# A change to a kernel

A Trainium2 kernel in raw Bass. Each change is traced through the code before it is run; then its result is given, and at the end why.

## The inputs

The reference program's inputs, by name, type and shape:

~~~text
x: float32 [64, 64, 256]
ctx_2048: float32 [64, 64, 256]
L0_ffn_w_r: float32 [256]
L0_ffn_b_r: float32 []
L0_ffn_w1: float32 [256, 1024]
L0_ffn_b1: float32 [1024]
L0_ffn_w2: float32 [1024, 256]
L0_ffn_b2: float32 [256]
L1_xattn_Wi: float32 [768, 16]
L1_xattn_bi: float32 [16]
L1_xattn_Wf: float32 [768, 16]
L1_xattn_bf: float32 [16]
L1_xattn_ln_scale: float32 [256]
L1_ffn_w1: float32 [1024, 256]
L1_ffn_b1: float32 [1024]
L1_ffn_ln_g: float32 [1024]
L1_ffn_ln_b: float32 [1024]
L1_ffn_w2: float32 [256, 1024]
L1_ffn_b2: float32 [256]
L2_xattn_Wq: float32 [256, 256]
L2_xattn_bq: float32 [256]
L2_xattn_Wk: float32 [256, 256]
L2_xattn_bk: float32 [256]
L2_xattn_Wv: float32 [256, 256]
L2_xattn_bv: float32 [256]
L2_xattn_Wo: float32 [256, 256]
L2_xattn_bo: float32 [256]
L2_ffn_w_gate: float32 [1024, 256]
L2_ffn_w_up: float32 [1024, 256]
L2_ffn_w_down: float32 [256, 1024]
L3_xattn_decay: float32 []
L3_xattn_W_in: float32 [256, 256]
L3_xattn_b_in: float32 [256]
L3_xattn_W_out: float32 [256, 256]
L3_xattn_b_out: float32 [256]
L3_xattn_gamma: float32 [256]
L3_xattn_beta: float32 [256]
L3_ffn_kernel: float32 [256, 256]
L3_ffn_bias: float32 [256]
~~~

## The kernel

This version passes the check below. Parts that the changes do not touch are left out, as marked.

~~~python
from contextlib import ExitStack
import numpy as np
import concourse.bass as bass
from concourse import mybir
ALU = mybir.AluOpType
ACT = mybir.ActivationFunctionType
AX = mybir.AxisListType
F32 = mybir.dt.float32
BF16 = mybir.dt.bfloat16
P = 128
B, L, D = 64, 64, 256
N = B * L
T = N // P
G = 4
NG = T // G
KC = D // P
FF = 4 * D
NH0, DH0 = 8, 8
BH = B * NH0
NH, DH = 16, 16
# ... lines 21 to 28 left out
    def sb(self, name, shape, dt=F32):
        return self.ctx.enter_context(self.nc.sbuf_tensor(f"{self.name}_{name}", shape, dt))
# ... lines 31 to 40 left out
    def __init__(self, engine, done, per, i=0):
        self.engine, self.done, self.per, self.i, self.n = engine, done, per, i, 0
# ... lines 43 to 50 left out
def spread(ap, dim, n):
    return ap.unsqueeze(dim).to_broadcast(list(ap.shape[:dim]) + [n] + list(ap.shape[dim:]))
def prepare(nc, io, X, CT, ident, zq, ck, ST, wsum):
    with ExitStack() as ctx:
# ... lines 55 to 75 left out
        ready = s.sem("ready")
# ... lines 77 to 94 left out
        with nc.Block() as block:
# ... lines 96 to 182 left out
            def _(act):
# ... lines 184 to 203 left out
                nc.scalar.activation(keep[:, 0:1], decay[:], ACT.Exp, scale=-1.0).then_inc(expd, 1)
# ... lines 205 to 244 left out
def row_attention(nc, io, X, CT, ident, identb, zq, ck, o_dram, r_dram):
    R = 9 * DH0
# ... lines 247 to 252 left out
    SCALE = float(DH0) ** -0.5
    RING = (0, 1, 2, 0, 1, 2, 1, 2)
    VALUES_AT = {(3, 1): (0, 0), (1, 1): (1, 1)}
    with ExitStack() as ctx:
# ... lines 257 to 262 left out
        rest = s.sb("rest", [P, 2, NH0, 2])
# ... lines 264 to 275 left out
        ready, ident_set = s.sem("ready"), s.sem("ident_set")
        ones_set, ones_in = s.sem("ones_set"), s.sem("ones_in")
        group_in = [s.sem(f"group_in{n}") for n in range(BUFS)]
        scores, maxed, pool_step, split, turned, row_out = (
            s.sem(x) for x in ("scores", "maxed", "pool_step", "split", "turned", "row_out"))
# ... lines 281 to 301 left out
        with nc.Block() as block:
            @block.sync
            def _(sp):
# ... lines 305 to 333 left out
                def back(row, par, written):
                    sp.wait_ge(r_out[par], written)
                    r = r_dram.rearrange("a w m -> (a w) m")[bass.ds(row, 16)]
                    sp.dma_start(den[:, par].rearrange("p u m -> p (u m)"), spread(r, 1, DH0)).then_inc(o_back[par], 16)
# ... lines 338 to 362 left out
                for buf in range(BUFS):
                    sp.dma_start(K9[R:RM, buf].rearrange("p h u m -> p (h u) m"), spread(ones[:], 1, 2 * NH0)).then_inc(
# ... lines 365 to 370 left out
            def _(pool):
# ... lines 372 to 386 left out
                def split_max(u, b):
# ... lines 388 to 396 left out
                    nc.gpsimd.tensor_tensor(p[:, 2], rest[:, 1], zero[:], ALU.add).then_inc(split, 1)
# ... lines 398 to 415 left out
            def _(pe):
# ... lines 417 to 432 left out
                def turn_max(n, k):
                    pe.wait_ge(split, n)
# ... lines 435 to 484 left out
            def _(act):
# ... lines 486 to 490 left out
                def exp(m, b, p):
# ... lines 492 to 494 left out
                    nc.scalar.activation(E[:, 2 * b + p // 2, 2 * (p % 2):2 * (p % 2) + 2], psT[:, p % 2], ACT.Exp,
                                         scale=SCALE).then_inc(exped, 1)
# ... lines 497 to 515 left out
            def _(dve):
                def slot(i, k):
                    n = i * 8 + k
                    if is_unit(n):
                        if past(n, 2):
                            dve.wait_ge(split, n - 1)
# ... lines 522 to 527 left out
                    if k % 4 == 3 and is_pair(i * 2 + c):
# ... lines 529 to 531 left out
                        nc.vector.reciprocal(inv[:, c % 2], inv[:, c % 2]).then_inc(inverted, 1)
# ... lines 533 to 552 left out
def is_group(g):
    return not isinstance(g, int) or 0 <= g < NG
# ... lines 555 to 592 left out
def selected_ffn(nc, io, X, ident):
    FC = FF // P
    SL = 2 * KEEP
    with ExitStack() as ctx:
# ... lines 597 to 606 left out
        sc = s.sb("sc", [P, 2, G])
        same = s.sb("same", [P, P])
        own = s.sb("own", [P, L])
        before = s.sb("before", [P, L])
        slot = s.sb("slot", [P, SL])
        diag = s.sb("diag", [P, G, L])
        work = s.sb("work", [P, 3, G, L])
# ... lines 614 to 626 left out
        w_in, ready = s.sem("w_in"), s.sem("ready")
# ... lines 628 to 632 left out
        with nc.Block() as block:
            @block.sync
            def _(sp):
# ... lines 636 to 639 left out
                sp.dma_start(b2[:], spread(io["L0_ffn_b2"], 0, P)).then_inc(w_in, 16)
                sp.dma_start(wr[:], spread(io["L0_ffn_w_r"], 0, P)).then_inc(w_in, 16)
                sp.dma_start(br[:], spread(io["L0_ffn_b_r"], 0, P)).then_inc(w_in, 16)
# ... lines 643 to 667 left out
            def _(dve):
                def front(g, w):
# ... lines 670 to 684 left out
                    R = psR[:, :, 0:L]
# ... lines 686 to 695 left out
                def back(g, w):
# ... lines 697 to 699 left out
                    nc.vector.tensor_tensor(OS[:], psO[:], spread(b2[:], 1, 2), ALU.add).then_inc(os_done, 1)
# ... lines 701 to 748 left out
                def step(g, w):
                    if is_group(g - 1):
                        gather_and_widen(g - 1, 1 - w)
                    if is_group(g):
                        front(g, w)
                    if is_group(g - 1):
                        narrow_and_scatter(g - 1)
# ... lines 756 to 780 left out
def turn_weights(nc, name, ident, matrices, loads=()):
    with ExitStack() as ctx:
        s = Scope(nc, ctx, name)
        M = len(matrices)
# ... lines 785 to 812 left out
class Heads:
# ... lines 814 to 890 left out
    def out(self):
        return self.psO[:, 0:NH * VW].rearrange("p (h d) -> p h d", d=VW)
def gated_attention(nc, io, X, CT, ident, identb, KX, VB, rows_dram):
    NG2 = 2 * NH
    GH = G * NH
    MX_ROW, A_ROW, ROWS = L, L + 3 * HC, L + 3 * HC + 6
    LOW = -3.0e38
    with ExitStack() as ctx:
        s = Scope(nc, ctx, "gatt")
        norm = Norm(nc, s, X)
        heads = Heads(nc, s, ident, KX, VB, 3, True)
# ... lines 902 to 908 stand in the diff
        Z = s.sb("Z", [P, G, D])
        V2 = s.sb("V2", [P, BG, D])
        gates = s.sb("gates", [P, G, NG2])
        fw = s.sb("fw", [P, 5, G, NH])
# ... lines 913 to 926 stand in the diff
         pair_steps, split_steps, split, rows_out, m_turned, m_taken, decayed, d_done, v_copied) = (s.sem(x) for x in (
             "w_in", "ready", "wc_steps", "kx_set", "v_in", "z_turned", "q_taken", "gated", "f_steps", "f_exp",
             "f_ln", "summed", "a_turned", "pair_steps", "split_steps", "split", "rows_out", "m_turned", "m_taken",
             "decayed", "d_done", "v_copied"))
        c_steps, v_steps, s_steps, e_done, sq_done, v_ln, r_done, scaled, x_done, const_set, og_set, g_taken, g_turned = (s.sem(x) for x in (
            "c_steps", "v_steps", "s_steps", "e_done", "sq_done", "v_ln", "r_done", "scaled", "x_done", "const_set", "og_set", "g_taken", "g_turned"))
        rows_in = [s.sem(f"rows_in{w}") for w in range(2)]
# ... lines 934 to 940 stand in the diff
            return 0 <= t < T
        def at(n):
            return n // G, n % G
        with nc.Block() as block:
            @block.sync
            def _(sp):
                with nc.allow_non_contiguous_dma(reason="16 gates for each feature"):
                    for part, W in enumerate((WZ, WC, WV_)):
                        for n, name in enumerate(("Wi", "Wf")):
                            sp.dma_start(W[:, :, n * NH:(n + 1) * NH],
                                         io["L1_xattn_" + name][part * D:(part + 1) * D, :].rearrange(
                                             "(k p) h -> p k h", p=P)).then_inc(w_in, 16)
                sp.dma_start(gbias[0:NH, :], spread(io["L1_xattn_bi"], 1, 1)).then_inc(w_in, 16)
                sp.dma_start(gbias[NH:NG2, :], spread(io["L1_xattn_bf"], 1, 1)).then_inc(w_in, 16)
                sp.dma_start(lscale[:], spread(io["L1_xattn_ln_scale"], 0, P)).then_inc(w_in, 16)
# ... lines 956 to 958 left out
                def rows_of_context(g):
                    for hp in range(2):
                        sp.dma_start(V2[hp * L:(hp + 1) * L], c_dram[:, g * BG:(g + 1) * BG, :]).then_inc(v_in, 16)
                def decay_rows(g):
                    w = g % 2
                    sp.wait_ge(split, g + 1)
                    if g > 1:
                        sp.wait_ge(rows_in[w], (g // 2) * ROWS_IN)
                    sp.dma_start(rows_dram[w].rearrange("n p h t -> h n p t"), parts[:]).then_inc(rows_out, 16)
# ... lines 968 to 973 stand in the diff
                                "(x h) t -> h x t", h=HC)).then_inc(rows_in[w], 16)
                    for u in range(2):
                        for_u = rows_dram[w, 0].rearrange("p h (u t) -> u p h t", u=2)[u]
                        sp.dma_start(R[A_ROW + 3 * u:A_ROW + 3 * u + 3, w].rearrange("p j c h t -> p (j c h) t"),
# ... lines 978 to 987 left out
                                heads.kx_in[half], 16)
                rows_of_context(0)
# ... lines 990 to 1000 stand in the diff
                gp = nc.gpsimd
                norm.constants(pool)
                norm.on_pool(pool, 0)
                step = Steps(pool, ready, READY)
# ... lines 1005 to 1011 left out
                step(gp.memset(rbase[:], 0.0))
                select(rbase[:], ALU.not_equal, 1.0, 0, 1, [[0, HC], [-1, L]])
                for p in range(3):
                    select(rbase[:], ALU.not_equal, 1.0, -MX_ROW - p * HC, 1, [[-1, HC], [0, L]])
                step(gp.memset(lbase[:], 0.0))
                select(lbase[0:L], ALU.is_ge, -BIG, 0, -1, [[0, 2], [1, L]])
                for p in range(3):
                    select(lbase[:], ALU.not_equal, 1.0, -A_ROW - p, 1, [[-3, 2], [0, L]])
# ... lines 1020 to 1022 left out
                def split_rows(g):
# ... lines 1024 to 1033 left out
                    gp.tensor_copy(parts[:, :, 2], rest[:, 1]).then_inc(split, 1)
# ... lines 1035 to 1040 left out
            def _(dve):
# ... lines 1042 to 1059 left out
                def running_maximum(g):
                    step = Steps(dve, pair_steps, PPER, g)
                    dve.wait_ge(a_turned, g + 1)
                    if g > 0:
                        dve.wait_ge(split, g)
# ... lines 1065 to 1071 left out
                def take_maximum(g):
                    dve.wait_ge(m_turned, g + 1)
                    v.tensor_copy(mx[:, g % 3].rearrange("p j h -> p (j h)"), psG[:, 0:GH]).then_inc(m_taken, 1)
                def weigh(t):
                    dve.wait_ge(d_done, t + 1)
                    for c in range(KC):
                        half = heads.PB[:, t % 2, c * HC:(c + 1) * HC, :]
                        dve.wait_ge(heads.half_scored if c == 0 else heads.scored, t + 1)
                        v.scalar_tensor_tensor(half, heads.psS[:, c].rearrange("p (h t) -> p h t", t=L),
                                               float(DH) ** -0.5, half, ALU.mult, ALU.mult).then_inc(heads.weighted, 1)
                def tail_centre(g):
                    step = Steps(dve, c_steps, CPER, g)
                    O = OG[:, g % 2, :, :, 0:DH]
                    dve.wait_ge(heads.o_taken, g * G + G)
                    step(v.tensor_tensor(tw[:, 0], mx[:, g % 3], cum[:, g % 3], ALU.add))
                    step(v.tensor_reduce(tw[:, 1], O, AX.X, ALU.add))
                    step(v.tensor_scalar(tw[:, 2], tw[:, 1], 1.0 / DH, None, ALU.mult))
                    if g > 1:
                        dve.wait_ge(x_done, g - 1)
                    step(v.tensor_tensor(cen[:, g % 2], O, spread(tw[:, 2], 3, DH), ALU.subtract))
                    step.end()
                def tail_below(g):
                    step = Steps(dve, v_steps, VPER, g)
                    dve.wait_ge(e_done, g + 1)
                    S = OG[:, g % 2, :, :, DH]
# ... lines 1097 to 1104 stand in the diff
                    dve.wait_ge(sq_done, g + 1)
# ... lines 1106 to 1121 stand in the diff
                    v.tensor_tensor(flat, flat, spread(lscale[:], 1, G), ALU.mult).then_inc(scaled, 1)
                    dve.wait_ge(scaled, g + 1)
                    xs = X[:, g * G:(g + 1) * G, :]
                    v.tensor_tensor(xs, xs, flat, ALU.add).then_inc(x_done, 1)
                norm.take_stats(dve, 0)
                v.memset(KX[:, 1], 0.0).then_inc(kx_set, 1)
# ... lines 1128 to 1161 stand in the diff
                            if is_group(g):
                                dve.wait_ge(z_turned, g * KC + KC)
                            norm.normalise(dve, g + 1, Z)
# ... lines 1165 to 1176 stand in the diff
                    if k == 0:
                        pe.wait_ge(norm.normed, g * G + G)
# ... lines 1179 to 1185 left out
                def gates_of(g):
# ... lines 1187 to 1191 left out
                    for n, (W, x) in enumerate([(WZ[:, k, :], heads.QT[:, g % 3, k, :]) for k in range(KC)]
                                               + [(WC[:, k, :], CT[:, k, of_c]) for k in range(KC)]):
                        mm = nc.tensor.matmul(psG[0:NG2, :], W, x, start=(n == 0), stop=(n == 2 * KC - 1))
                    mm.then_inc(gated, 1)
                def turn_gates(g):
                    pe.wait_ge(g_taken, g + 1)
                    for j in range(G):
                        mm = nc.tensor.transpose(psG[:, j * NG2:(j + 1) * NG2], GT[:, j * P:(j + 1) * P],
                                                 ident[0:NG2, 0:NG2])
                    mm.then_inc(g_turned, 1)
                def running_sums(g):
                    pe.wait_ge(f_steps, g * FPER + 4)
                    if g == 0:
                        pe.wait_ge(ready, READY)
                    nc.tensor.matmul(psG[:, 0:GH], tri[:], fw[:, 4].rearrange("p j h -> p (j h)"), start=True,
                                     stop=True).then_inc(summed, 1)
                def turn_a(g):
                    pe.wait_ge(f_steps, g * FPER + FPER)
                    nc.tensor.transpose(psG[0:GH, 0:P], a[:].rearrange("p j h -> p (j h)"), ident[:]).then_inc(
                        a_turned, 1)
                def turn_maximum(g):
                    pe.wait_ge(pair_steps, g * PPER + PPER - 1)
                    nc.tensor.transpose(psG[:, 0:GH], pair[:, 2], ident[0:GH, 0:GH]).then_inc(m_turned, 1)
                def decay(t):
# ... lines 1216 to 1219 left out
                    if t == 0:
                        pe.wait_ge(const_set, 2)
                    if t > 0:
                        pe.wait_ge(d_done, t)
                    for c in range(KC):
                        mm = nc.tensor.matmul(psA[:, c, :], LT[0:ROWS, w, j, c].rearrange("p u t -> p (u t)"),
                                              R[0:ROWS, w, j, c].rearrange("p h t -> p (h t)"), start=True, stop=True)
                    mm.then_inc(decayed, 1)
                turn_z(0, 0)
                turn_z(0, 1)
                gates_of(0)
# ... lines 1231 to 1237 stand in the diff
                        turn_gates(g)
                    if is_tile(t - 2):
# ... lines 1240 to 1245 left out
                    if is_tile(t - 1):
# ... lines 1247 to 1254 left out
                    if is_tile(t - 2):
                        tg, tj = at(t - 2)
                        if tj == 0:
                            pe.wait_ge(v_copied, tg * 2 + 2)
# ... lines 1259 to 1262 left out
            def _(act):
                sc = nc.scalar
                def query(g, k):
                    if k == 0 and g > 2:
                        act.wait_ge(heads.scored, (g - 2) * G)
                    act.wait_ge(z_turned, g * KC + k + 1)
# ... lines 1269 to 1274 stand in the diff
                def place_values(g):
                    act.wait_ge(v_in, g * 32 + 32)
                    if g == 0:
                        act.wait_ge(heads.set, 4)
                    if g > 1:
                        act.wait_ge(heads.valued, (g - 1) * G)
                    for hp in range(2):
                        rows = slice(hp * L, (hp + 1) * L)
                        sc.copy(VB[rows, g % 2, :, :, hp, 0:DH],
                                V2[rows].rearrange("p b (i h d) -> p b i h d", h=2, d=DH)[:, :, :, hp, :]).then_inc(
                                    v_copied, 1)
                def exp(t):
# ... lines 1287 to 1289 left out
                    sc.activation(heads.PB[:, t % 2].rearrange("p (c h) t -> p c (h t)", c=KC), psA[:], ACT.Exp).then_inc(
                        d_done, 1)
                def softplus(g):
                    act.wait_ge(f_steps, g * FPER + 2)
                    sc.activation(fw[:, 1], fw[:, 0], ACT.Exp).then_inc(f_exp, 1)
                def logarithms(g):
                    if is_group(g):
                        act.wait_ge(f_exp, g + 1)
                        if g == 0:
# ... lines 1299 to 1308 stand in the diff
                    if t == 0:
                        act.wait_ge(og_set, 1)
                    if j == 0 and g > 1:
                        act.wait_ge(v_steps, (g - 1) * VPER)
                    sc.copy(OG[:, g % 2, j], heads.out()).then_inc(heads.o_taken, 1)
                def tail(g):
                    act.wait_ge(c_steps, g * CPER + 1)
                    sc.activation(tw[:, 3], tw[:, 0], ACT.Exp, scale=-1.0).then_inc(e_done, 1)
                    act.wait_ge(c_steps, g * CPER + CPER)
                    sc.activation(OG[:, g % 2, :, :, 0:DH], cen[:, g % 2], ACT.Square).then_inc(sq_done, 1)
                query(0, 0)
                query(0, 1)
# ... lines 1321 to 1327 stand in the diff
                        tg, tj = at(t - 2)
                        heads.copy_turned(act, tg, tj)
                    if is_group(g + 1) and i == 3:
                        query(g + 1, 0)
                    if is_tile(t):
                        exp(t)
                    if is_group(g + 1) and i == 3:
# ... lines 1335 to 1348 stand in the diff
        s = Scope(nc, ctx, name)
        M = len(matrices)
        W = s.sb("W", [P, M, FF * D // P])
        R = s.sb("R", [P, M, FF * D // P], BF16)
# ... lines 1353 to 1361 left out
        with nc.Block() as block:
            @block.sync
            def _(sp):
                for m, (dram, WT, scale) in enumerate(matrices):
# ... lines 1366 to 1376 left out
            def _(dve):
                step = Steps(dve, steps, 4 * M)
                for m, (dram, WT, scale) in enumerate(matrices):
# ... lines 1380 to 1385 left out
                    nc.vector.tensor_scalar(R[:, m], W[:, m], -1.0, None, ALU.max).then_inc(ternary_done, 1)
# ... lines 1387 to 1417 left out
class Rounded:
    def __init__(self, nc, s, X, ident, rms_eps, floor):
# ... lines 1420 to 1436 left out
        self.set, self.rms_steps, self.r_done = s.sem("q_set"), s.sem("rms_steps"), s.sem("r_done")
# ... lines 1438 to 1443 left out
    def on_pool(self, pool, g):
        self.norm.on_pool(pool, g)
        if self.rms_eps:
# ... lines 1447 to 1452 left out
            gp.tensor_tensor(self.r[:], self.u[:, 2], n.mhalf[:], ALU.pow).then_inc(self.r_done, 1)
            step.end()
    def on_vector(self, dve, g, w, part):
# ... lines 1456 to 1460 left out
        if part == 2:
# ... lines 1462 to 1465 left out
            if self.rms_eps:
                dve.wait_ge(self.r_done, g + 1)
# ... lines 1468 to 1493 left out
class Down:
# ... lines 1495 to 1522 left out
    def power(self, pool, g):
        pool.wait_ge(self.steps, g * 6 + 1)
        self.nc.gpsimd.tensor_tensor(self.r[:], self.me[:], self.mhalf[:], ALU.pow).then_inc(self.r_done, 1)
# ... lines 1526 to 1535 left out
    def scales(self, dve, g, w):
        v = self.nc.vector
        step = Steps(dve, self.steps, 6, g)
        dve.wait_ge(self.squared, g * G + G)
        step(v.tensor_scalar(self.me[:], self.ms[:, w], 1.0 / FF, self.eps, ALU.mult, ALU.add))
        dve.wait_ge(self.r_done, g + 1)
# ... lines 1542 to 1549 left out
    def scale_and_round(self, act, g, j, Hj):
# ... lines 1551 to 1554 left out
        self.nc.scalar.activation(self.HM[:, j % 2], Hj, ACT.Identity, bias=self.magic[:, 0:1],
                                  scale=self.qs[:, j:j + 1]).then_inc(self.hm_done, 1)
# ... lines 1557 to 1590 left out
def normed_ffn(nc, io, X, ident, identb, bias_dram):
# ... lines 1592 to 1595 left out
    with ExitStack() as ctx:
# ... lines 1597 to 1615 left out
        rest = s.sb("rest", [P, 2, G])
# ... lines 1617 to 1634 left out
        ready, ident_set, small, b_split, b_out, b_in = (
            s.sem(x) for x in ("ready", "ident_set", "small", "b_split", "b_out", "b_in"))
        z_stats, z_pool, z_rstd, z_r, normed, z_steps, uw1_done, rounded = (
            s.sem(x) for x in ("z_stats", "z_pool", "z_rstd", "z_r", "normed", "z_steps", "uw1_done", "rounded"))
        z_turned, qt_done, split_steps, split, r_turned, r_done = (
            s.sem(x) for x in ("z_turned", "qt_done", "split_steps", "split", "r_turned", "r_done"))
# ... lines 1641 to 1645 left out
        def is_group(g):
            return 0 <= g < NG
# ... lines 1648 to 1660 left out
        with nc.Block() as block:
            @block.sync
            def _(sp):
# ... lines 1664 to 1666 left out
                for j in range(G):
                    sp.dma_start(B9[32 * j:32 * j + PAIRS], spread(bias_dram, 0, 3)).then_inc(b_in, 16)
            @block.gpsimd
            def _(pool):
# ... lines 1671 to 1692 left out
                def split_inverse(g):
# ... lines 1694 to 1703 left out
                    gp.tensor_tensor(p[:, 2], spread(rest[:, 1], 2, 3), zero[:], ALU.add).then_inc(split, 1)
# ... lines 1705 to 1713 left out
                def add_b2(c):
                    pool.wait_ge(x_done, c * G + G)
                    xs = X[:, c * G:c * G + G, :]
                    gp.tensor_tensor(xs, xs, spread(b2[:], 1, G), ALU.add).then_inc(b2_added, 1)
# ... lines 1718 to 1731 left out
            def _(dve):
                v = nc.vector
                def split_bias():
                    v.reciprocal(one_u1[:], u1[:]).then_inc(small, 1)
# ... lines 1736 to 1765 left out
                def z_scales(g):
# ... lines 1767 to 1772 left out
                    if g > 0:
                        dve.wait_ge(split, g)
                    v.reciprocal(zinv[:], unit[:]).then_inc(z_steps, 1)
# ... lines 1776 to 1813 left out
                def scales(c):
# ... lines 1815 to 1820 left out
                    v.reciprocal(hinv[:], hunit[:]).then_inc(h_steps, 1)
# ... lines 1822 to 1883 left out
            def _(pe):
# ... lines 1885 to 1894 left out
                def turn_inverse(g):
                    pe.wait_ge(split, g + 1)
# ... lines 1897 to 1899 left out
                def first(g, j):
# ... lines 1901 to 1910 left out
                    if j == 0:
                        pe.wait_ge(r_done, g + 1)
# ... lines 1913 to 1928 left out
                def product(c, j):
# ... lines 1930 to 1933 left out
                    if j == 0:
                        pe.wait_ge(r_done, min(c + 3, NG))
# ... lines 1936 to 1966 left out
            def _(act):
# ... lines 1968 to 1972 left out
                def copy_inverse(g):
                    act.wait_ge(r_turned, g + 1)
                    nc.scalar.copy(R9[:, g % 2, :], psR).then_inc(r_done, 1)
                def silu(g, j):
# ... lines 1977 to 1981 left out
                    nc.scalar.activation(H[:, g % 3, j], psH[:, j % 2], ACT.Silu,
                                         scale=uw1[:, g % 2, j:j + 1]).then_inc(silued, 1)
# ... lines 1984 to 1994 left out
                def scale_up(c, j):
                    if j == 0:
                        act.wait_ge(h_steps, c * 6 + 6)
                    nc.scalar.activation(H[:, c % 3, j], H[:, c % 3, j], ACT.Identity, bias=up_magic[:, 0:1],
                                         scale=hqs[:, j:j + 1]).then_inc(hm_done, 1)
# ... lines 2000 to 2036 left out
def softmax_attention(nc, io, X, CT, ident, KX, VB):
    V_AT = [[], [], [], [0, 1, 2], [3, 4, 5], [6, 7]]
    with ExitStack() as ctx:
# ... lines 2040 to 2063 left out
        with nc.Block() as block:
# ... lines 2065 to 2075 left out
            def _(pool):
                norm.constants(pool)
                def back(g, w):
                    pool.wait_ge(x_done, g * G + G)
                    xs = X[:, bass.ds(g * G, G), :]
                    nc.gpsimd.tensor_tensor(xs, xs, spread(bo[:], 1, G), ALU.add).then_inc(bo_added, 1)
                def step(g, w):
                    if is_group(g + 1):
                        norm.on_pool(pool, g + 1)
                    if is_group(g - 1):
                        back(g - 1, 1 - w)
# ... lines 2087 to 2112 left out
                def step(g, w):
                    bg = g - 1
                    for i in range(G + 2):
                        if is_group(bg) and 1 <= i < G:
                            max_and_shift(bg, i)
                        if is_group(g) and i == G + 1:
                            max_and_shift(g, 0)
                        if is_group(g):
                            for b in V_AT[i]:
                                values_of(g, w, b)
                        if is_group(bg) and 1 <= i <= G:
                            t = bg * G + i - 1
                            p = (i - 1) % 2
                            dve.wait_ge(heads.valued, t + 1)
                            v.reciprocal(rs[:, p], heads.out()[:, :, DH]).then_inc(inverted, 1)
                            dve.wait_ge(inverted, t + 1)
                            if later(bg, 1) or i > 2:
                                dve.wait_ge(ao_turned, t - 1)
                            v.tensor_tensor(AO[:, p], heads.out()[:, :, 0:DH], spread(rs[:, p], 2, DH),
                                            ALU.mult).then_inc(heads.o_taken, 1)
                        if is_group(bg) and i >= 2:
                            t = bg * G + i - 2
                            dve.wait_ge(projected, t + 1)
                            v.tensor_tensor(X[:, t, :], psF[:, 0:D], X[:, t, :], ALU.add).then_inc(x_done, 1)
                        if is_group(g + 1) and i == 1:
                            norm.take_stats(dve, g + 1)
                        if is_group(g + 1) and i == 3:
                            dve.wait_ge(used, g * 6 + 2)
                            norm.normalise(dve, g + 1, Z)
# ... lines 2142 to 2187 left out
                def step(g, w):
                    bg, bw = g - 1, 1 - w
                    if is_group(bg):
                        pe.wait_ge(v_taken, (bg + 1) * 2 * BG)
                    for i in range(G + 2):
                        if is_group(bg) and 1 <= i < G:
                            heads.scores(pe, bg, bw, i)
                        if is_group(g) and i == G + 1:
                            pe.wait_ge(taken, g * 6 + 4)
                            heads.scores(pe, g, w, 0)
                        if is_group(bg) and i >= 2:
                            turn_out(bg, i - 2)
                        if is_group(bg) and 1 <= i <= G:
                            heads.turn(pe, bg, i - 1)
                        if is_group(g):
                            if i == 0:
                                z_turned(g)
                            if i == 1:
                                project(g, 0, WQ, ZT)
                            if i == 2:
                                pe.wait_ge(c_in, g * 16 + 16)
                                project(g, 1, WK, CG)
                            for b in V_AT[i]:
                                values_of(g, b)
                        if is_group(bg) and 1 <= i <= G:
                            heads.values(pe, bg, bw, i - 1)
                        if is_group(bg) and i >= 2:
                            project_out(bg, i - 2)
                rounds(pe, step, NG)
            @block.scalar
            def _(act):
                SCALE = float(DH) ** -0.5
                def exp(g, i):
                    act.wait_ge(heads.s_taken, g * G + i + 1)
                    nc.scalar.activation(heads.PB[:, i % 2], heads.PB[:, i % 2], ACT.Exp,
                                         scale=SCALE).then_inc(heads.weighted, 1)
                def step(g, w):
                    bg = g - 1
                    for i in range(G + 2):
                        if is_group(bg) and i >= 2:
                            j = i - 2
                            t = bg * G + j
                            act.wait_ge(ao_turned, t + 1)
                            if later(bg, 1) or j > 1:
                                act.wait_ge(projected, t - 1)
                            nc.scalar.copy(AT[:, j % 2].rearrange("p c t -> p (c t)"), psF[:, 0:D]).then_inc(
                                at_done, 1)
                        if is_group(bg) and 1 <= i <= G:
                            heads.copy_turned(act, bg, i - 1)
                        if is_group(g) and i == 0:
                            for k in range(KC):
                                act.wait_ge(used, g * 6 + k + 1)
                                nc.scalar.copy(ZT[:, k, :], psG[:, k, :]).then_inc(taken, 1)
                        if is_group(g) and i == 1:
                            if later(g, 2):
                                act.wait_ge(heads.scored, g * G - G)
                            for e in range(KC):
                                act.wait_ge(used, g * 6 + 3 + e)
                                nc.scalar.activation(heads.QT[:, w, e, :], psG[:, e, :], ACT.Identity,
                                                     bias=bq[:, e:e + 1]).then_inc(taken, 1)
                        if is_group(g) and i == 2:
                            for half in range(2):
                                act.wait_ge(heads.kx_in[half], g * 256)
                            for e in range(KC):
                                act.wait_ge(used, g * 6 + 5 + e)
                                nc.scalar.activation(KT[:, e, :], psG[:, e, :], ACT.Identity,
                                                     bias=bk[:, e:e + 1]).then_inc(taken, 1)
                        if is_group(bg) and 1 <= i < G:
                            exp(bg, i)
                        if is_group(g) and i == G + 1:
                            exp(g, 0)
                rounds(act, step, NG)
def gated_ffn(nc, io, X, ident, identb, late, ST, wsum, sums):
# ... lines 2261 to 2263 left out
    with ExitStack() as ctx:
# ... lines 2265 to 2272 left out
        S = s.sb("S", [P, 2, HALF])
# ... lines 2274 to 2291 left out
        ready, ident_set, small = s.sem("ready"), s.sem("ident_set"), s.sem("small")
# ... lines 2293 to 2299 left out
        def is_group(g):
            return 0 <= g < NG
# ... lines 2302 to 2314 left out
        with nc.Block() as block:
# ... lines 2316 to 2544 left out
            def _(act):
# ... lines 2546 to 2549 left out
                def silu(g, j):
# ... lines 2551 to 2553 left out
                    for h in range(2):
# ... lines 2555 to 2557 left out
                        nc.scalar.activation(S[:, h, :], psG[:, h, :], ACT.Silu,
                                             scale=uwg[:, g % 2, j:j + 1]).then_inc(silued, 1)
# ... lines 2560 to 2568 left out
                def scale_up(c, j):
                    if j == 0:
                        act.wait_ge(h_steps, c * 6 + 6)
                    nc.scalar.activation(H[:, c % 2, j], H[:, c % 2, j], ACT.Identity, bias=up_magic[:, 0:1],
                                         scale=hqs[:, j:j + 1]).then_inc(hm_done, 1)
# ... lines 2574 to 2625 left out
def late_setups(nc, io, ident, identb, matrices, late, ST, wsum, sums):
    NB = 8
    with ExitStack() as ctx:
        s = Scope(nc, ctx, "setups")
        M = len(matrices)
        W = s.sb("W", [P, M, FF * D // P])
        R = s.sb("R", [P, M, FF * D // P], BF16)
# ... lines 2633 to 2793 left out
def final_stages(nc, io, X, ident, late, sums, out):
# ... lines 2795 to 2797 left out
    with ExitStack() as ctx:
# ... lines 2799 to 2813 left out
        ready, ident_set = s.sem("ready"), s.sem("ident_set")
# ... lines 2815 to 2823 left out
        def is_group(g):
            return 0 <= g < NG
        def group(g):
            return X[:, g * G:g * G + G, :]
        with nc.Block() as block:
# ... lines 2829 to 2994 left out
            def _(act):
                sc = nc.scalar
                def normalise_x(g):
# ... lines 2998 to 3000 left out
                    for j in range(G):
                        sc.activation(Y[:, g % 2, j], X[:, g * G + j, :], ACT.Identity, bias=shift[:, 0, 1, j:j + 1],
                                      scale=rstd[:, 0, j:j + 1]).then_inc(x_normed, 1)
                def normalise_z(g):
# ... lines 3005 to 3007 left out
                    for j in range(G):
                        sc.activation(Z[:, g % 2, j], X[:, g * G + j, :], ACT.Identity, bias=shift[:, 1, 1, j:j + 1],
                                      scale=rstd[:, 2, j:j + 1]).then_inc(z_normed, 1)
                def round_z(g):
                    act.wait_ge(z_steps, g * 3 + 3)
                    for j in range(G):
                        sc.activation(Z[:, g % 2, j], Z[:, g % 2, j], ACT.Identity, bias=low_magic[:, 0:1],
                                      scale=inv[:, j:j + 1]).then_inc(z_rounded, 1)
# ... lines 3016 to 3020 left out
                def round_v(g):
                    act.wait_ge(v_steps, g * 3 + 3)
                    for j in range(G):
                        sc.activation(V[:, j], V[:, j], ACT.Identity, bias=magic[:, 0:1],
                                      scale=vinv[:, j:j + 1]).then_inc(v_rounded, 1)
# ... lines 3026 to 3092 left out
~~~

## The check

Each version is built for the chip and then run in the instruction-level simulator with its race detector on. The run must end, and the outputs must be finite and agree with the reference within bounds. A version can fail by a data race, a semaphore race, a deadlock, NaN or inf, wrong values, a read of memory that it has not written, or a refusal by the build. The simulator fills memory that was never written with NaN and refuses most reads of bytes that still belong to an earlier tile.

## Change 1, to the kernel above

~~~diff
--- before.py
+++ after.py
@@ -902,7 +902,8 @@
         heads.s_taken = heads.weighted
         WZ, WC, WV_ = (s.sb(x, [P, KC, NG2]) for x in ("WZ", "WC", "WV"))
         gbias = s.sb("gbias", [NG2, 1])
-        GT = s.sb("GT", [NG2, G * P])
+        work = s.sb("work", [GH, G * P])
+        GT, rest = work[0:NG2], work[:].rearrange("p (n c t) -> p n c t", n=2, c=2)
         lscale = s.sb("lscale", [P, D])
         tri = s.sb("tri", [P, P])
         one = s.sb("one", [P, 1])
@@ -913,14 +914,13 @@
         cum, mx = s.sb("cum", [P, 3, G, NH]), s.sb("mx", [P, 3, G, NH])
         a = s.sb("a", [P, G, NH])
         pair = s.sb("pair", [GH, 3, P])
-        rest = s.sb("rest", [GH, 2, 2, P])
         parts = s.sb("parts", [GH, 2, 3, P], BF16)
         rbase, lbase = s.sb("rbase", [P, HC, L], BF16), s.sb("lbase", [P, 2, L], BF16)
         R = s.sb("R", [P, 2, G, KC, HC, L], BF16)
         LT = s.sb("LT", [P, 2, G, KC, 2, L], BF16)
         OG = s.sb("OG", [P, 2, G, NH, VW])
         cen = s.sb("cen", [P, 2, G, NH, DH])
-        tw = s.sb("tw", [P, 11, G, NH])
+        tw = s.sb("tw", [P, 14, G, NH])
         psA = s.ps("psA", [P, 2, HC * L])
         psG = s.ps("psG", [P, 512])
         (w_in, ready, wc_steps, kx_set, v_in, z_turned, q_taken, gated, f_steps, f_exp, f_ln, summed, a_turned,
@@ -934,7 +934,7 @@
         READY = 15
         FPER, PPER, CPER, VPER, SPER = 6, 4, 4, 9, 6
         ROWS_IN = 16 * 5
-        SLOTS = T + 15
+        SLOTS = T + 16
         def is_group(g):
             return 0 <= g < NG
         def is_tile(t):
@@ -968,6 +968,8 @@
                     sp.wait_ge(rows_out, g * 16 + 16)
                     if g > 1:
                         sp.wait_ge(decayed, (g - 1) * G)
+                    if g == 0:
+                        sp.wait_ge(const_set, 2)
                     for p in range(3):
                         sp.dma_start(LT[MX_ROW + p * HC:MX_ROW + (p + 1) * HC, w].rearrange(
                             "h j c u t -> h (j c) (u t)"), rows_dram[w, 1, p].rearrange(
@@ -990,11 +992,12 @@
                 keys(0, 0)
                 keys(0, 1)
                 for g in range(NG):
+                    if g > 0:
+                        sp.wait_ge(v_copied, g * 2)
+                        rows_of_context(g)
                     decay_rows(g)
                     if g > 0:
                         keys(g, 0)
-                        sp.wait_ge(v_copied, g * 2)
-                        rows_of_context(g)
                         keys(g, 1)
             @block.gpsimd
             def _(pool):
@@ -1097,8 +1100,8 @@
                     step(v.scalar_tensor_tensor(tw[:, 4], S, -1.0, S, ALU.mult, ALU.max))
                     step(v.tensor_tensor(tw[:, 4], tw[:, 4], tw[:, 3], ALU.max))
                     step(v.tensor_scalar(tw[:, 4], tw[:, 4], 1e-6, None, ALU.add))
-                    step(v.reciprocal(tw[:, 5], tw[:, 4]))
-                    step(v.tensor_tensor(tw[:, 8], tw[:, 5], tw[:, 5], ALU.mult))
+                    step(v.reciprocal(tw[:, 5 + 6 * (g % 2)], tw[:, 4]))
+                    step(v.tensor_tensor(tw[:, 8], tw[:, 5 + 6 * (g % 2)], tw[:, 5 + 6 * (g % 2)], ALU.mult))
                 def tail_variance(g):
                     step = Steps(dve, v_steps, VPER, g)
                     step.n = 5
@@ -1106,16 +1109,16 @@
                     step(v.tensor_reduce(tw[:, 9], OG[:, g % 2, :, :, 0:DH], AX.X, ALU.add))
                     step(v.tensor_tensor(tw[:, 10], tw[:, 8], tw[:, 9], ALU.mult))
                     step(v.tensor_scalar(tw[:, 1], tw[:, 10], 1.0 / DH, None, ALU.mult))
-                    step(v.tensor_scalar(tw[:, 6], tw[:, 1], 1e-6, None, ALU.add))
+                    step(v.tensor_scalar(tw[:, 6 + 6 * (g % 2)], tw[:, 1], 1e-6, None, ALU.add))
                     step.end()
                 def tail_scale(g):
                     step = Steps(dve, s_steps, SPER, g)
                     dve.wait_ge(r_done, g + 1)
-                    step(v.tensor_tensor(tw[:, 4], tw[:, 7], tw[:, 7], ALU.mult))
-                    step(v.tensor_tensor(tw[:, 4], tw[:, 4], tw[:, 6], ALU.mult))
+                    step(v.tensor_tensor(tw[:, 4], tw[:, 7 + 6 * (g % 2)], tw[:, 7 + 6 * (g % 2)], ALU.mult))
+                    step(v.tensor_tensor(tw[:, 4], tw[:, 4], tw[:, 6 + 6 * (g % 2)], ALU.mult))
                     step(v.tensor_scalar(tw[:, 4], tw[:, 4], -0.5, 1.5, ALU.mult, ALU.add))
-                    step(v.tensor_tensor(tw[:, 9], tw[:, 4], tw[:, 7], ALU.mult))
-                    step(v.tensor_tensor(tw[:, 8], tw[:, 9], tw[:, 5], ALU.mult))
+                    step(v.tensor_tensor(tw[:, 9], tw[:, 4], tw[:, 7 + 6 * (g % 2)], ALU.mult))
+                    step(v.tensor_tensor(tw[:, 8], tw[:, 9], tw[:, 5 + 6 * (g % 2)], ALU.mult))
                     step(v.tensor_tensor(cen[:, g % 2], cen[:, g % 2], spread(tw[:, 8], 3, DH), ALU.mult))
                     step.end()
                     flat = cen[:, g % 2].rearrange("p j h d -> p j (h d)")
@@ -1128,34 +1131,37 @@
                 norm.normalise(dve, 0, Z)
                 dve.wait_ge(w_in, 144)
                 v.tensor_tensor(WC[:], WC[:], WV_[:], ALU.add).then_inc(wc_steps, 1)
-                dve.wait_ge(ready, READY)
-                v.tensor_copy(R[:].rearrange("p w j c h t -> p (w j c) (h t)"),
-                              spread(rbase[:].rearrange("p h t -> p (h t)"), 1, 2 * G * KC)).then_inc(const_set, 1)
-                v.tensor_copy(LT[:].rearrange("p w j c u t -> p (w j c) (u t)"),
-                              spread(lbase[:].rearrange("p u t -> p (u t)"), 1, 2 * G * KC)).then_inc(const_set, 1)
                 for n in range(SLOTS):
                     g, i = at(n)
                     if i == 0:
                         if is_group(g):
                             front_gates(g)
-                        if is_tile(n - 7):
-                            weigh(n - 7)
+                        if is_tile(n - 5):
+                            weigh(n - 5)
+                        if is_group(g - 3):
+                            tail_below(g - 3)
                         if is_group(g):
                             front_logs(g)
                         if is_group(g - 3):
-                            tail_centre(g - 3)
+                            tail_variance(g - 3)
                     if i == 1:
                         if is_group(g):
                             front_sums(g)
-                        if is_tile(n - 7):
-                            weigh(n - 7)
+                        if is_tile(n - 5):
+                            weigh(n - 5)
                         if is_group(g + 1):
                             norm.take_stats(dve, g + 1)
                         if is_group(g):
                             running_maximum(g)
+                        if g == 0:
+                            dve.wait_ge(ready, READY)
+                            v.tensor_copy(R[:].rearrange("p w j c h t -> p (w j c) (h t)"),
+                                          spread(rbase[:].rearrange("p h t -> p (h t)"), 1, 2 * G * KC)).then_inc(const_set, 1)
+                            v.tensor_copy(LT[:].rearrange("p w j c u t -> p (w j c) (u t)"),
+                                          spread(lbase[:].rearrange("p u t -> p (u t)"), 1, 2 * G * KC)).then_inc(const_set, 1)
                     if i == 2:
-                        if is_tile(n - 7):
-                            weigh(n - 7)
+                        if is_tile(n - 5):
+                            weigh(n - 5)
                         if is_group(g):
                             take_maximum(g)
                         if is_group(g + 1):
@@ -1165,12 +1171,10 @@
                         if is_group(g - 4):
                             tail_scale(g - 4)
                     if i == 3:
-                        if is_group(g - 3):
-                            tail_below(g - 3)
-                        if is_tile(n - 7):
-                            weigh(n - 7)
-                        if is_group(g - 3):
-                            tail_variance(g - 3)
+                        if is_tile(n - 5):
+                            weigh(n - 5)
+                        if is_group(g - 2):
+                            tail_centre(g - 2)
             @block.tensor
             def _(pe):
                 def turn_z(g, k):
@@ -1231,7 +1235,7 @@
                 turn_gates(0)
                 for n in range(SLOTS):
                     g, i = at(n)
-                    t = n - 6
+                    t = n - 4
                     if is_tile(t):
                         decay(t)
                     if is_group(g) and g > 0 and i == 0:
@@ -1269,6 +1273,8 @@
                     sc.copy(heads.QT[:, g % 3, k, :], psG[:]).then_inc(q_taken, 1)
                 def copy_gates(g):
                     act.wait_ge(gated, g + 1)
+                    if g > 0:
+                        act.wait_ge(split, g)
                     if g == 0:
                         act.wait_ge(w_in, 144)
                     sc.activation(GT[:], psG[0:NG2, :], ACT.Identity, bias=gbias[:, 0:1]).then_inc(g_taken, 1)
@@ -1299,10 +1305,11 @@
                             act.wait_ge(ready, READY)
                         sc.activation(fw[:, 2], fw[:, 1], ACT.Ln, bias=one[:, 0:1]).then_inc(f_ln, 1)
                     if is_group(g - 4):
+                        odd = 6 * (g % 2)
                         act.wait_ge(v_steps, (g - 3) * VPER)
-                        sc.activation(tw[:, 10], tw[:, 6], ACT.Ln).then_inc(v_ln, 1)
+                        sc.activation(tw[:, 7 + odd], tw[:, 6 + odd], ACT.Ln).then_inc(v_ln, 1)
                         act.wait_ge(v_ln, g - 3)
-                        sc.activation(tw[:, 7], tw[:, 10], ACT.Exp, scale=-0.5).then_inc(r_done, 1)
+                        sc.activation(tw[:, 7 + odd], tw[:, 7 + odd], ACT.Exp, scale=-0.5).then_inc(r_done, 1)
                 def take_output(t):
                     g, j = at(t)
                     act.wait_ge(heads.valued, t + 1)
@@ -1321,7 +1328,7 @@
                 copy_gates(0)
                 for n in range(SLOTS):
                     g, i = at(n)
-                    t = n - 6
+                    t = n - 4
                     if is_group(g) and i == 0:
                         softplus(g)
                     if is_tile(t - 2):
@@ -1335,14 +1342,14 @@
                         query(g + 1, 1)
                     if i == 0:
                         logarithms(g)
-                    if is_group(g - 3) and i == 1:
-                        tail(g - 3)
                     if is_tile(t - 2):
                         take_output(t - 2)
+                    if is_group(g) and i == 3:
+                        place_values(g)
                     if is_group(g + 1) and i == 3:
                         copy_gates(g + 1)
-                    if is_group(g - 1) and i == 3:
-                        place_values(g - 1)
+                    if is_group(g - 2) and i == 3:
+                        tail(g - 2)
 def ternary(nc, name, identb, matrices, loads=()):
     NB = 8
     with ExitStack() as ctx:
~~~

### Trace

1. The diff, in order.
- `GT` and `rest` become views of one `work` [GH, G*P]: GT is rows 0..31, rest is all 64 rows.
- `tw` grows from 11 to 14 planes.
- `SLOTS` goes from T+15 to T+16.
- SP: `decay_rows(0)` gains `wait_ge(const_set, 2)`, and `rows_of_context(g)` moves ahead of `decay_rows(g)`.
- DVE: planes 5 and 6, and the reads of 7, become `+ 6*(g%2)`. The copies into R and LT move to slot 1. `weigh` moves from n-7 to n-5. `tail_below` and `tail_variance` go to i=0, and `tail_centre` to i=3 for g-2.
- PE and ACT: `t = n - 4`.
- ACT: `copy_gates(g)` waits `split` >= g, Ln writes plane 7/13, `place_values(g)` is one group earlier, and `tail(g-2)` runs at i=3.

2. Shapes and space. T=32, G=4, NG=8, GH=64, NG2=32. `work` is 512 fp32 = 2*2*128, so the rearrange fits, and `GT[:, j*P:(j+1)*P]` is still [32,128] from partition 0. `tw` adds 3*64*4 = 768 bytes, while dropping one of two 2048-byte tensors saves more. Plane indices reach 7+6 = 13 of 14. All operands keep their engines and memories, so nothing new is illegal.

3. Can Pool's `rest` overwrite GT before PE reads it? `turn_gates(g)` reads GT; later on PE, `turn_a(g)` increments `a_turned`. The Trainium skill's TensorE page has matmuls start and complete in program order. `running_maximum(g)` begins with `dve.wait_ge(a_turned, g + 1)`, and the split consumes its `pair`. The head of `split_rows` is left out, but its input comes from those steps, so its writes follow the PE reads.

4. The other direction: ACT's GT for g+1 over `rest` of g. `copy_gates(g+1)` waits `split` >= g+1, which is incremented by the last Pool copy of group g, the reader of `rest[:, 1]`. For g=0 there is no earlier user. Does that wait make a cycle? `split` for group g follows `running_maximum(g)` on DVE at slot 4g+1; ACT waits at slot 4g+3. Neither DVE nor Pool needs ACT's `copy_gates(g+1)` to get there.

5. Constants. R and LT are now filled after `running_maximum(0)`, so the split of group 0 can finish before the fill. SP could then DMA rows beneath the fill, but `if g == 0: sp.wait_ge(const_set, 2)` stands before both row loops. PE has `pe.wait_ge(const_set, 2)` at t == 0, and group 1's rows follow in SP's own queue. The fill needs `ready`, from Pool, which waits on nothing from it here.

The old `dve.wait_ge(ready, READY)` also covered everything later on DVE. Which DVE work now precedes it? `front_logs(0)` follows `f_ln`, whose ACT instruction waits READY; sums and maximum follow `running_sums(0)`, which also waits it. Only `front_gates(0)` is uncovered; its lines are left out, and nothing printed shows a Pool constant there.

6. Main pipeline. For tile t: decay and exp at slot t+4, scores and `weigh` at t+5, values and `take_output` at t+6. Before, all were two slots later, with the same relative offsets. Tile 0 decays at slot 4; its rows come from `running_maximum(0)` in slot 1. Tile 16 decays at slot 20; group 4's maximum is in slot 17. Tile 31 decays at 35 and leaves at 37, below 48. `decay_rows(4)` needs `decayed` >= 12, that is tile 11, at slot 15.

7. SP order. `rows_of_context(g)` waits `v_copied` >= 2g, from `place_values(g-1)` at slot 4g-1. That one needs the previous context rows, already issued, and for g > 2 `heads.valued` >= 4(g-2), reached at slot 4g-3. `place_values(4)` at slot 19 waits for valued 12 (tile 11, slot 17), and PE first reads that VB at slot 22. V2 is overwritten only after both copies. The waits inside `keys` are left out; `decay_rows(g)` still precedes `keys(g, ...)`, so PE can reach the scores a key reload might await.

8. Tail for group a. Centre is at group slot a+2, i=3; below and variance at a+3, i=0; Ln and Exp at a+4, i=0; scale at a+4, i=2.
- `o_taken` 4a+4 is tile 4a+3, at slot 4a+9 = (a+2, i=1), before the centre.
- `cen`: centre(a) waits `x_done` >= a-1, set by scale(a-2) at (a+2, i=2), one slot before.
- Group 7: centre at slot 39, variance at 40, logarithms at 44, scale at 46. 48 slots cover it.

9. Does the overlap corrupt `tw`? Between variance(a) and scale(a) come scale(a-1), centre(a+1), below(a+1) and variance(a+1). Values that must survive are reciprocal, variance and rsqrt of a. For a=2 they sit in 5, 6, 7; group 3 writes 11, 12, 13. Group 4's below comes at slot 28, after scale(2) at slot 26. ACT's `odd = 6 * (g % 2)` handles group g-4, of equal parity. Planes 1, 4, 8, 9, 10 are DVE scratch, consumed within a DVE block or the back-to-back below/variance pair; ACT no longer writes plane 10.

10. ACT-side planes. Plane 0 is rewritten by centre(a+1), but below(a) has waited `e_done` >= a+1. Plane 3 is rewritten by tail(a+1) after the first step of centre(a+1), which follows below(a). Plane 7 of a-2 is read by scale(a-2) at (a+2, i=2); ACT writes it for a after `v_steps` (a+1)*9, from variance(a) at a+3. The in-place Exp waits `v_ln`.

11. OG. `take_output` of tile 4g at (g+1, i=2) waits `v_steps` >= 9(g-1), that is variance(g-2), done at (g+1, i=0). Square writes OG only after all four `c_steps`, and the sum column is untouched by it. For mx and cum, three planes deep, centre(g) at g+2 is earlier than their reuse at g+3.

12. Cycle between ACT and DVE? ACT at slot 4g+3 ends on `c_steps` of group g-2, supplied by DVE in that slot after `weigh(4g-2)`. That needs exp at slot 4g+2 and PE's scores at 4g+3, neither behind `tail`. DVE at the next i=0 then waits `e_done` and `sq_done`, already issued. `front_logs(g)` waits `f_ln`, whose ACT predecessors need DVE work only up to `front_gates(g)`; the g-4 part needs variance from one group slot earlier. The chain always points backwards.

13. Weighing. The riskiest access is Pool's `rest` sharing bytes with GT; `act.wait_ge(split, g)` and `dve.wait_ge(a_turned, g + 1)` close it in both directions. Parity planes and the new `const_set` wait close the rest. Remaining doubt lies in unprinted waits in `keys`, `front_gates` and `split_rows`. The forecast is a pass.

Verdict before the run: it passes the check (chance of passing: 84 in 100).

### Result

The version passed the check. It also gave the right result on a Trainium2 chip.

## Why change 1 passed

A near version failed with a data race:

~~~text
RaceCondition: Single-core race (core 0)
WRITE(gatt_LT) without proper synchronization with prior op WRITE(gatt_LT) which is DVE instruction #941, but this WRITE is only synchronized with DVE instructions through #939. The current op is SDMA packets on HWDGE queue of SP (qSPDynamicHW) engines 0,1,2,3,4,5,6,7 (#551 on engine 0).
Prior Instruction I-7630 : DVE TensorCopy out=[dt.bfloat16@gatt_LT_set:[[2048, 128], [1, 2048]]] in=[dt.bfloat16@gatt_lbase_set:[[128, 128], [0, 16], [1, 128]]]  update:S[gatt_const_set]++1
[cut]
~~~

From that version to this one (the hunks that bear on the fault; 7 others are left out):

~~~diff
--- before.py
+++ after.py
@@ -969,4 +969,6 @@
                     if g > 1:
                         sp.wait_ge(decayed, (g - 1) * G)
+                    if g == 0:
+                        sp.wait_ge(const_set, 2)
                     for p in range(3):
                         sp.dma_start(LT[MX_ROW + p * HC:MX_ROW + (p + 1) * HC, w].rearrange(
~~~

The place where it could most easily have broken is group 0's row DMA into `LT` and `R`. The change moves the two constant fills behind `running_maximum(0)`, so `split` for group 0 no longer implies that the fills are done. In the kernel before the change they stood ahead of the slot loop; `running_maximum(0)` came later on the same DVE queue, and its result led to `split` and then to SP.

What keeps the order now is `if g == 0: sp.wait_ge(const_set, 2)`, ahead of both row loops. The near version lacks these lines, and its message names the pair: an SP-queue DMA write of `gatt_LT` against DVE #941, the `TensorCopy` from `gatt_lbase` that increments `gatt_const_set`, with synchronization only through #939. That the `split` chain supplied the #939 is likely. Both fills cover both halves of `LT` and `R`; group 1's rows are issued later on SP, after the same wait.

The deciding rule comes from the message and the code: a wait on a compute instruction's increment covers the producer's compute instructions up to that one, not a later one. The change's other parts, such as the shared `work` buffer and the parity planes, do not figure in the near message, and no run shown removes them alone.

The trace in hindsight. The forecast was right. Step 5 decided it: it saw that SP "could then DMA rows beneath the fill" and closed that with the `const_set` wait, which the near message confirms. Step 13 ranked the GT and `rest` sharing as riskiest instead.

Step 9 is false in "back-to-back below/variance pair": `front_logs(g)` stands between them for groups g below 8; its body is left out. The other numbers recount correctly, among them slot 46 for `tail_scale(7)` out of 48.

Steps 3, 5, 6, 7 and 12 leaned partly on left-out lines: the head of `split_rows`, `front_gates`, the PE score calls, the waits in `keys`, and the other front routines. The pass settles those doubts for the simulator, and the chip run gave the right result.

To carry over. When a constant fill moves later on its engine, check each reader or overwriter that relied on a semaphore raised after the fill's old place; here the SP row DMA needed its own wait on `const_set`.
